# A change to a kernel

A Trainium2 kernel in Tile for eight cores. Each change is traced through the code before it is run; then its result is given, and at the end why.

## The inputs

From the reference program:

~~~python
kernel_name = 'mk_xattn_ffn_d1_seqx_r4_c6ec25'
~~~

The reference program's inputs, by name, type and shape, before any split over the cores:

~~~text
x: bfloat16 [16, 128, 256]
ctx_1024: bfloat16 [16, 128, 256]
L0_xattn_wqg: bfloat16 [256]
L0_xattn_bqg: bfloat16 [256]
L0_xattn_wkg: bfloat16 [256]
L0_xattn_bkg: bfloat16 [256]
L0_xattn_wvg: bfloat16 [256]
L0_xattn_bvg: bfloat16 [256]
L0_xattn_wql: bfloat16 [256]
L0_xattn_bql: bfloat16 [256]
L0_xattn_wkl: bfloat16 [256]
L0_xattn_bkl: bfloat16 [256]
L0_xattn_wvl: bfloat16 [256]
L0_xattn_bvl: bfloat16 [256]
L0_xattn_wp: bfloat16 [256]
L0_xattn_bp: bfloat16 [256]
L0_ffn_gate_w: bfloat16 [256, 8]
L0_ffn_w1: bfloat16 [8, 256, 1024]
L0_ffn_b1: bfloat16 [8, 1024]
L0_ffn_w2: bfloat16 [8, 1024, 256]
L0_ffn_b2: bfloat16 [8, 256]
~~~

## The kernel

This version passes the check below.

~~~python
from contextlib import ExitStack
import concourse.bass as bass
import concourse.tile as tile
from concourse import mybir
from concourse.libnrt import PhysicalAddress, get_dma_mask_from_physical, logical_to_physical_core_id
BF = mybir.dt.bfloat16
F16 = mybir.dt.float16
F32 = mybir.dt.float32
I32 = mybir.dt.int32
ALU = mybir.AluOpType
ACTF = mybir.ActivationFunctionType
AX = mybir.AxisListType
ET = mybir.EngineType
def input_shard_spec():
    ax = ("core_a", "core_b", "hbm")
    return {
        "x": (ax, None, None),
        "ctx_1024": (ax, None, None),
        "L0_ffn_w1": (None, None, "hbm"),
        "L0_ffn_b1": (None, "hbm"),
        "L0_ffn_w2": (None, "hbm", None),
    }
def kernel(tc, ins, outs):
    nc = tc.nc
    P = 128
    NW = (5, 2, 6, 8, 6, 10)
    x, ctx, out = ins["x"], ins["ctx_1024"], outs[0]
    L = lambda n: ins["L0_xattn_" + n]
    row = lambda ap: ap[:].unsqueeze(0)
    V, A, G, T, S = nc.vector, nc.scalar, nc.gpsimd, nc.tensor, nc.sync
    with (
        tc.sbuf_pool(name="const", bufs=1) as cp,
        tc.sbuf_pool(name="wk", bufs=1) as wp,
        tc.sbuf_pool(name="wgt", bufs=1) as wg,
        tc.sbuf_pool(name="hp", bufs=2) as hp,
        tc.psum_pool(name="po_", bufs=2) as pp,
        tc.manual_schedule(engines={ET.PE, ET.Activation, ET.DVE, ET.Pool, ET.SP}),
        ExitStack() as late,
    ):
        early = ExitStack()
        pa = early.enter_context(tc.psum_pool(name="pa", bufs=3))
        ph = early.enter_context(tc.psum_pool(name="ph", bufs=3))
        def bank(shape, dt, name, pool=None):
            pool = pool or pa
            return pool.tile(shape, dt, name=name, tag="bank")
        xs = wp.tile([P, 2, 256], BF, name="xs")
        cs = wp.tile([P, 2, 256], BF, name="cs")
        wq = cp.tile([P, 2, 256], BF, name="wq")
        krow = cp.tile([P, 2, 2, 256], BF, name="krow")
        brow = cp.tile([P, 2, 256], BF, name="brow")
        vv = cp.tile([5, 256], BF, name="vv")
        wpr = cp.tile([1, 256], BF, name="wpr")
        gw = cp.tile([P, 2, 8], BF, name="gw")
        b1r = cp.tile([P, 128], BF, name="b1r")
        b2r = cp.tile([8, 256], BF, name="b2r")
        w1t = [wg.tile([P, 2, 512], BF, name=f"w1_{e}") for e in range(8)]
        w2t = [wg.tile([P, 4, 256], BF, name=f"w2_{e}") for e in range(8)]
        def load_w(i):
            e = i // 2
            if i % 2 == 0:
                S.dma_start(out=w1t[e][:], in_=ins["L0_ffn_w1"][e, :, :].rearrange("(k p) f -> p k f", p=P))
            else:
                S.dma_start(out=w2t[e][:], in_=ins["L0_ffn_w2"][e, :, :].rearrange("(t p) d -> p t d", p=P))
        vrow = lambda i: vv[i:i + 1, :]
        A.preload_act_table_set("natural_log_exp_and_others")
        S.dma_start(out=xs[:], in_=x[:, :, :].rearrange("b n c -> n b c"))
        A.dma_start(out=cs[:], in_=ctx[:, :, :].rearrange("b n c -> n b c"))
        bro = lambda n: row(L(n)).to_broadcast([P, 256])
        S.dma_start(out=krow[:, 0, 0, :], in_=bro("wkg"))
        A.dma_start(out=wq[:, 0, :], in_=bro("wqg"))
        S.dma_start(out=krow[:, 0, 1, :], in_=bro("wkl"))
        A.dma_start(out=wq[:, 1, :], in_=bro("wql"))
        S.dma_start(out=gw[:], in_=ins["L0_ffn_gate_w"][:, :].rearrange("(k p) e -> p k e", p=P))
        S.dma_start(out=wpr[:], in_=row(L("wp")))
        S.dma_start(out=vrow(0), in_=row(L("bp")))
        ident = cp.tile([P, P], BF, name="ident")
        V.memset(ident[:], 0.0)
        V.memset(b1r[:], 0.0)
        G.affine_select(out=ident[:], in_=ident[:], compare_op=ALU.not_equal, fill=1.0, base=0, pattern=[[-1, P]], channel_multiplier=1)
        for i, n in ((0, "bqg"), (1, "bql")):
            G.dma_start(out=brow[:, i, :], in_=bro(n))
        for i, n in ((0, "bkg"), (1, "bkl")):
            G.dma_start(out=krow[:, 1, i, :], in_=bro(n))
        for i, n in ((2, "wvl"), (4, "bvl")):
            G.dma_start(out=vrow(i), in_=row(L(n)))
        load_w(0)
        for i, n in ((1, "wvg"), (3, "bvg")):
            S.dma_start(out=vrow(i), in_=row(L(n)))
        for i in range(1, 3):
            load_w(i)
        S.dma_start(out=b1r[0:32, :], in_=ins["L0_ffn_b1"][:, :].rearrange("e (t f) -> (e t) f", f=128))
        load_w(3)
        load_w(4)
        S.dma_start(out=b2r[:], in_=ins["L0_ffn_b2"][:, :])
        for i in range(5, 10):
            load_w(i)
        tri = cp.tile([P, P], BF, name="tri")
        ones = cp.tile([P, P], BF, name="ones")
        tie = cp.tile([1, 2, 8], BF, name="tie")
        epsc = cp.tile([P, 1], F32, name="epsc")
        aTb = [wp.tile([P, 4, P], BF, name=f"aTb{b}") for b in range(2)]
        V.memset(ones[:], 1.0)
        step1 = cp.tile([P, 18], F32, name="step1")
        mskp = cp.tile([P, 2, 9], BF, name="mskp")
        msk = mskp[:, :, 0:8]
        V.memset(mskp[:], 0.0)
        V.memset(step1[:], 1.0)
        V.memset(step1[:, 8:9], 0.0)
        mcs = cp.tile([P, 19], BF, name="mcs")
        V.memset(mcs[:, 0:1], 0.0)
        V.memset(epsc[:], 1e-5)
        ci = wp.tile([1, 19], I32, name="ci")
        for i, c in enumerate((1, 2, 256)):
            V.memset(ci[0:1, i:i + 1], c)
        least = cp.tile([1, 2, 8], F32, name="least")
        V.memset(least[0:1, 0, :], 1.0)
        V.memset(least[0:1, 1, :], 0.0)
        cx = wp.tile([1, 16], I32, name="cx")
        gz = cp.tile([P, 2, 2, 2, 8], BF, name="gz")
        V.memset(gz[:], 0.0)
        for b in range(2):
            V.memset(aTb[b][:], 0.0)
        ctp = bank([P, 2, 2, 128], BF, "ctp")
        xtp = bank([P, 2, 2, 128], BF, "xtp")
        warm = [bank([P, 4, 128], F32, "warm0")]
        def keep_warm(n, wide=False):
            for _ in range(n):
                if wide:
                    T.matmul(warm[-1][:], lhsT=ones[:], rhs=ones[:].unsqueeze(1).to_broadcast([P, 4, 128]), start=True, stop=True)
                else:
                    T.matmul(warm[-1][:, 0, :], lhsT=ones[:], rhs=ones[:], start=True, stop=True)
        keep_warm(NW[0], True)
        yT = wp.tile([P, 2, 768], BF, name="yT")
        yP = wp.tile([P, 2, 768], BF, name="yP")
        yr = wp.tile([P, 2, 512], BF, name="yr")
        xo = wp.tile([P, 2, 768], BF, name="xo")
        xr = wp.tile([P, 2, 768], BF, name="xr")
        yl = [wp.tile([P, 2, 256], BF, name=f"yl{i}") for i in range(7)]
        y7 = wp.tile([P, 2, 768], BF, name="y7")
        for t in yl[0:4]:
            V.memset(t[:], 0.0)
        for t in yl[4:6]:
            A.copy(out=t[:], in_=aTb[0][:].rearrange("p (k a) n -> p k (a n)", k=2))
        st = wp.tile([P, 2, 6], F32, name="st")
        mv = wp.tile([P, 2, 2], F32, name="mv")
        rs = wp.tile([P, 2], F32, name="rs")
        q0 = wp.tile([P, 2, 256], BF, name="q0")
        qq = wp.tile([P, 2, 2, 256], BF, name="qq")
        kk = [wp.tile([P, 2, 256], BF, name=f"kk{b}") for b in range(2)]
        gmean = cp.tile([P, 8], F32, name="gmean")
        gwc = cp.tile([P, 2, 8], F32, name="gwc")
        wp2 = cp.tile([P, 2], F32, name="wp2")
        xT = wp.tile([P, 2, 2, 128], BF, name="xT")
        cT = wp.tile([P, 2, 2, 128], BF, name="cT")
        colp = bank([P, 12], F32, "colp", ph)
        for b in range(2):
            V.bn_stats(out=st[:, b, :], in_=xs[:, b, :])
            V.bn_aggr(out=mv[:, b, :], in_=st[:, b, :])
            A.activation(out=rs[:, b:b + 1], in_=mv[:, b, 1:2], func=ACTF.Ln, bias=epsc[:], scale=1.0)
            A.activation(out=rs[:, b:b + 1], in_=rs[:, b:b + 1], func=ACTF.Exp, scale=-0.5)
        def mk_kk(eng, b, g):
            eng.tensor_tensor(out=kk[b][:, g, :], in0=cs[:, b, :], in1=krow[:, 0, g, :], op=ALU.mult)
        def mk_q0(b):
            V.tensor_scalar(out=q0[:, b, :], in0=xs[:, b, :], scalar1=mv[:, b, 0:1], scalar2=rs[:, b:b + 1], op0=ALU.subtract, op1=ALU.mult)
        def mk_qq(b, g):
            V.tensor_tensor(out=qq[:, b, g, :], in0=q0[:, b, :], in1=wq[:, g, :], op=ALU.mult)
        mk_kk(G, 1, 0)
        mk_kk(V, 0, 0)
        mk_q0(0)
        mk_kk(V, 0, 1)
        mk_qq(0, 0)
        mk_qq(0, 1)
        mk_q0(1)
        mk_kk(V, 1, 1)
        mk_qq(1, 0)
        for h in range(2):
            for b in range(2):
                T.transpose(ctp[:, h, b, :], cs[:, b, h * 128:(h + 1) * 128], ident[:])
        for h in range(2):
            for b in range(2):
                T.transpose(xtp[:, h, b, :], xs[:, b, h * 128:(h + 1) * 128], ident[:])
        A.copy(out=cT[:], in_=ctp[:])
        A.copy(out=xT[:], in_=xtp[:])
        scs = [bank([P, 4, 64], F32, f"sc{b}", ph) for b in range(2)]
        begun = {}
        def sc_mm(b, bq, bk, gs=(0, 1), stop=False):
            for g in gs:
                for p in range(2):
                    for u in range(2):
                        c = p * 128 + u * 64
                        lt = brow[:, g, c:c + 64] if bq else qq[:, b, g, c:c + 64]
                        rt = krow[:, 1, g, c:c + 64] if bk else kk[b][:, g, c:c + 64]
                        T.matmul(scs[b][u * 64:(u + 1) * 64, g * 2 + p, :], lhsT=lt, rhs=rt, start=(b, u) not in begun, stop=(stop and g == 1 and p == 1), skip_group_check=True)
                        begun[b, u] = True
        mxs = [wp.tile([P, 2, 4], F32, name=f"mx{b}") for b in range(2)]
        def row_max(b):
            V.tensor_reduce(out=mxs[b][:, 0, :], in_=scs[b][:], axis=AX.X, op=ALU.max)
        def neg_max(b):
            V.tensor_scalar(out=mxs[b][:, 1, :], in0=mxs[b][:, 0, :], scalar1=-1.0 / 16.0, scalar2=None, op0=ALU.mult)
        a, c = (0,), (1,)
        keep_warm(NW[1])
        sc_mm(0, True, False)
        sc_mm(0, True, True, a)
        sc_mm(0, False, False, a)
        sc_mm(0, False, True, a)
        sc_mm(0, False, False, c)
        sc_mm(0, True, True, c)
        sc_mm(0, False, True, c, stop=True)
        row_max(0)
        mk_qq(1, 1)
        sc_mm(1, True, True)
        for h in range(2):
            T.matmul(colp[:, 8 + h:9 + h], lhsT=wpr[0:1, h * 128:(h + 1) * 128], rhs=ones[0:1, 0:1], start=True, stop=True)
        for k in range(2):
            T.matmul(colp[:, 0:8], lhsT=ones[:], rhs=gw[:, k, :], start=(k == 0), stop=(k == 1))
        sc_mm(1, True, False)
        for g in range(2):
            sc_mm(1, False, True, (g,))
            sc_mm(1, False, False, (g,), stop=True)
        colb = bank([P, 2, 6], BF, "colb", pp)
        b1c = cp.tile([P, 48], F32, name="b1c")
        for h in range(2):
            T.transpose(colb[:, h, 0:5], vv[:, h * 128:(h + 1) * 128], ident[0:5, 0:5])
        keep_warm(NW[2])
        neg_max(0)
        V.tensor_scalar(out=gmean[:], in0=colp[:, 0:8], scalar1=1.0 / 256.0, scalar2=None, op0=ALU.mult)
        V.tensor_scalar(out=wp2[:], in0=colp[:, 8:10], scalar1=2.0, scalar2=None, op0=ALU.mult)
        V.tensor_tensor(out=gwc[:], in0=gw[:], in1=gmean[:].unsqueeze(1).to_broadcast([P, 2, 8]), op=ALU.subtract)
        tiei = cp.tile([1, 2, 8], F32, name="tiei")
        G.iota(tiei[:], pattern=[[0, 2], [1, 8]], base=0, channel_multiplier=0, allow_small_or_imprecise_dtypes=True)
        G.tensor_scalar(out=tie[:], in0=tiei[:], scalar1=-1e-30, scalar2=None, op0=ALU.mult)
        gh = cp.tile([P, 2, 2, 8], BF, name="gh")
        gwp = cp.tile([P, 2, 8], F32, name="gwp")
        gph = cp.tile([P, 2, 2, 8], BF, name="gph")
        G.tensor_copy(out=gh[:, 0, :, :], in_=gwc[:])
        G.tensor_tensor(out=gh[:, 1, :, :], in0=gwc[:], in1=gh[:, 0, :, :], op=ALU.subtract)
        G.tensor_tensor(out=gwp[:], in0=gwc[:], in1=wp2[:].unsqueeze(2).to_broadcast([P, 2, 8]), op=ALU.mult)
        G.tensor_copy(out=gph[:, 0, :, :], in_=gwp[:])
        G.tensor_tensor(out=gph[:, 1, :, :], in0=gwp[:], in1=gph[:, 0, :, :], op=ALU.subtract)
        for u in range(2):
            G.tensor_copy(out=gz[u * 64:(u + 1) * 64, u, :, :, :], in_=gph[u * 64:(u + 1) * 64, :, :, :])
        w64 = cp.tile([P, 2, 2, 64], BF, name="w64")
        for p in range(2):
            V.tensor_scalar(out=w64[:, :, p, :], in0=ident[:].rearrange("k (u d) -> k u d", u=2), scalar1=wp2[:, p:p + 1], scalar2=None, op0=ALU.mult)
        vT = {(g, h): wp.tile([P, 2, 128], BF, name=f"vT{g}{h}") for g in range(2) for h in range(2)}
        exs = [wp.tile([P, 4, 64], F32, name=f"ex{b}") for b in range(2)]
        sms = [wp.tile([P, 4], F32, name=f"sm{b}") for b in range(2)]
        ats = [wp.tile([P, 4, 64], BF, name=f"at{b}") for b in range(2)]
        rcs = [wp.tile([P, 4], F32, name=f"r{b}") for b in range(2)]
        vcol = cp.tile([P, 2, 6], F32, name="vcol")
        bpc = cp.tile([P, 2], BF, name="bpc")
        def recip(b, js):
            V.reciprocal(out=rcs[b][:, js], in_=sms[b][:, js])
        def norm_a(b, js):
            V.tensor_tensor(out=ats[b][:, js, :], in0=exs[b][:, js, :], in1=rcs[b][:, js].unsqueeze(2).to_broadcast([P, 2, 64]), op=ALU.mult)
        ja, jb = slice(0, 2), slice(2, 4)
        def mk_vT(eng, g, h):
            eng.tensor_scalar(out=vT[g, h][:], in0=cT[:, h, :, :], scalar1=vcol[:, h, 1 + g:2 + g], scalar2=vcol[:, h, 3 + g:4 + g], op0=ALU.mult, op1=ALU.add)
        for j in range(4):
            A.activation(out=exs[0][:, j, :], in_=scs[0][:, j, :], func=ACTF.Exp, scale=1.0 / 16.0, bias=mxs[0][:, 1, j:j + 1], accum_out=sms[0][:, j:j + 1])
        row_max(1)
        V.tensor_copy(out=vcol[:, :, 0:5], in_=colb[:, :, 0:5])
        V.tensor_copy(out=bpc[:], in_=colb[:, :, 0])
        neg_max(1)
        for j in range(4):
            A.activation(out=exs[1][:, j, :], in_=scs[1][:, j, :], func=ACTF.Exp, scale=1.0 / 16.0, bias=mxs[1][:, 1, j:j + 1], accum_out=sms[1][:, j:j + 1])
        recip(0, ja)
        mk_vT(V, 0, 0)
        norm_a(0, ja)
        recip(0, jb)
        mk_vT(V, 1, 1)
        norm_a(0, jb)
        recip(1, ja)
        norm_a(1, ja)
        recip(1, jb)
        norm_a(1, jb)
        mk_vT(G, 0, 1)
        mk_vT(G, 1, 0)
        iotap1 = cp.tile([P, 512], F16, name="iotap1")
        G.affine_select(out=tri[:], in_=ones[:], compare_op=ALU.is_ge, fill=0.0, base=0, pattern=[[1, P]], channel_multiplier=-1)
        G.iota(iotap1[:], pattern=[[1, 512]], base=1, channel_multiplier=0, allow_small_or_imprecise_dtypes=True)
        for t in (xo, xr):
            G.memset(t[:, :, 512:768], 0.0)
        zps = bank([P, 2, 8], F32, "zps", ph)
        def z_pre():
            T.matmul(zps[:], lhsT=ones[0:1, :], rhs=tie[:], start=True, stop=False, skip_group_check=True)
            for b in range(2):
                for p in range(2):
                    for l in range(2):
                        T.matmul(zps[:, b, :], lhsT=xT[:, p, b, :], rhs=gh[:, l, p, :], start=False, stop=False, skip_group_check=True)
            for p in range(2):
                for l in range(2):
                    T.matmul(zps[:], lhsT=bpc[:, p:p + 1].to_broadcast([P, P]), rhs=gh[:, l, p, :].unsqueeze(1).to_broadcast([P, 2, 8]), start=False, stop=False, skip_group_check=True)
        pos = []
        def po_pre(b):
            po = bank([P, 256], F32, f"po{b}", pp)
            T.matmul(po[:], lhsT=ident[:], rhs=xs[:, b, :], start=True, stop=False, skip_group_check=True)
            T.matmul(po[:], lhsT=ones[0:1, :], rhs=vv[0:1, :], start=False, stop=False, skip_group_check=True)
            pos.append(po)
        po_pre(0)
        po_pre(1)
        z_pre()
        keep_warm(NW[3])
        wps, whi = [None] * 2, [None] * 2
        atps = [[None] * 2 for _ in range(2)]
        def w_mm(b):
            wps[b] = bank([P, 4, 2, 8], F32, f"wps{b}")
            for j in range(4):
                for u in range(2):
                    T.matmul(wps[b][u * 64:(u + 1) * 64, j, :, :], lhsT=ats[b][:, j, :], rhs=gz[:, u, :, j % 2, :], start=(j == 0), stop=(j == 3), skip_group_check=True)
        def tr_mm(b):
            atps[b] = [bank([P, 4, 64], F32, f"atp{b}{u}", (pa, ph)[b]) for u in range(2)]
            for j in range(4):
                for u in range(2):
                    sl = slice(u * 64, (u + 1) * 64)
                    T.matmul(atps[b][u][sl, j, :], lhsT=ats[b][:, j, :], rhs=w64[:, u, j % 2, :], start=True, stop=True)
        def a_ev(b):
            if b == 0:
                A.copy(out=aTb[b][0:64, :, 0:64], in_=atps[b][0][0:64, :, :])
            else:
                V.tensor_copy(out=aTb[b][0:64, :, 0:64], in_=atps[b][0][0:64, :, :])
            A.copy(out=aTb[b][64:128, :, 64:128], in_=atps[b][1][64:128, :, :])
        def w_ev(b):
            whi[b] = wp.tile([P, 4, 8], BF, name=f"whi{b}")
            with nc.allow_low_precision(reason="sum of two fp32, rounded once"):
                V.tensor_reduce(out=whi[b][:], in_=wps[b][:].rearrange("p j l e -> p j e l"), axis=AX.X, op=ALU.add)
        def z_mm(b):
            for j in range(4):
                g, p = j // 2, j % 2
                T.matmul(zps[:, b, :], lhsT=vT[g, p][:, b, :], rhs=whi[b][:, j, :], start=False, stop=(j == 3), skip_group_check=True)
        def po_mm(b):
            for p in range(2):
                for g in range(2):
                    T.matmul(pos[b][:, p * 128:(p + 1) * 128], lhsT=vT[g, p][:, b, :], rhs=aTb[b][:, g * 2 + p, :], start=False, stop=(p == 1 and g == 1), skip_group_check=True)
        m8 = wp.tile([P, 2, 8], F32, name="m8")
        st2 = wp.tile([P, 2, 6], F32, name="st2")
        mv2 = wp.tile([P, 2, 2], F32, name="mv2")
        rs2 = wp.tile([P, 2], F32, name="rs2")
        nmr = wp.tile([P, 2], F32, name="nmr")
        xn = wp.tile([P, 2, 256], BF, name="xn")
        tr_mm(0)
        w_mm(0)
        a_ev(0)
        w_ev(0)
        tr_mm(1)
        w_mm(1)
        po_mm(0)
        a_ev(1)
        w_ev(1)
        po_mm(1)
        z_mm(0)
        z_mm(1)
        cum = bank([P, 48], F32, "cum")
        gp = bank([P, 4, 8], F32, "gp")
        warm.append(bank([P, 4, 128], F32, "warm1"))
        groups = ((1,), (2,), (3,), (4,), (5,), (6,), (7,))
        slot = {r: (g, i) for g, rs_ in enumerate(groups) for i, r in enumerate(rs_)}
        mine = wp.tile([P, 2, 256], BF, name="mine")
        every = [wp.tile([P, len(rs_), 512], BF, name=f"every{g}") for g, rs_ in enumerate(groups)]
        with tc.collective(replica_groups=[list(range(8))], shared_outs=[xr[:], cx[:], yr[:]] + [t[:] for t in every], sems=4 + len(groups)) as cc:
            xsems, ysem, csem = cc.sems[0:2], cc.sems[2], cc.sems[3]
            def to_peer(sem, moves):
                for arm in tc.SwitchCoreId([ET.Pool], n=128):
                    me, peer = (logical_to_physical_core_id(arm.logical ^ i, arm.node_id_4, trn_type="TRN2") for i in (0, 1))
                    pa_ = PhysicalAddress.from_phys(peer, node_id=arm.node_id_4)
                    mask = get_dma_mask_from_physical(me, peer)
                    assert bin(mask).count("1") == 16
                    for dst, src in moves:
                        cc.remote_dma(dst, src, remote_sem=sem, pid=pa_.pnc, routing_id=pa_.rid, dma_engine_mask=mask)
            V.bn_stats(out=st2[:, 0, :], in_=pos[0][:])
            V.bn_aggr(out=mv2[:, 0, :], in_=st2[:, 0, :])
            T.matmul(cum[:, 0:32], lhsT=b1r[0:32, :], rhs=ident[0:32, 0:32], start=True, stop=False, skip_group_check=True)
            for k in range(2):
                T.matmul(cum[:, 32 + 8 * k:40 + 8 * k], lhsT=b2r[:, k * 128:(k + 1) * 128], rhs=ident[0:8, 0:8], start=False, stop=(k == 1), skip_group_check=True)
            def rstd(b):
                A.activation(out=rs2[:, b:b + 1], in_=mv2[:, b, 1:2], func=ACTF.Ln, bias=epsc[:], scale=1.0)
                A.activation(out=rs2[:, b:b + 1], in_=rs2[:, b:b + 1], func=ACTF.Exp, scale=-0.5)
            rstd(0)
            for b in range(2):
                V.max(out=m8[:, b, :], in_=zps[:, b, :])
            for b in range(2):
                V.tensor_scalar(out=mskp[:, b, 0:8], in0=zps[:, b, :], scalar1=m8[:, b, 1:2], scalar2=None, op0=ALU.is_ge)
            V.tensor_tensor_scan(out=mcs[:, 1:19], data0=step1[:], data1=mskp[:].rearrange("p b e -> p (b e)"), initial=0.0, op0=ALU.mult, op1=ALU.add)
            def norm_x(b):
                V.scalar_tensor_tensor(out=nmr[:, b:b + 1], in0=mv2[:, b, 0:1], scalar=-1.0, in1=rs2[:, b:b + 1], op0=ALU.mult, op1=ALU.mult)
                A.activation(out=xn[:, b, :], in_=pos[b][:], func=ACTF.Identity, scale=rs2[:, b:b + 1], bias=nmr[:, b:b + 1])
            norm_x(0)
            A.copy(out=b1c[:], in_=cum[:])
            V.bn_stats(out=st2[:, 1, :], in_=pos[1][:])
            keep_warm(NW[4])
            for b in range(2):
                T.matmul(gp[:, 1 + b, :], lhsT=tri[:], rhs=mskp[:, b, 0:8], start=(b == 0), stop=False, skip_group_check=True)
            T.matmul(gp[:, 2, :], lhsT=ones[:], rhs=mskp[:, 0, 0:8], start=False, stop=False, skip_group_check=True)
            for b in range(2):
                T.matmul(gp[:, 1:4, :], lhsT=ones[:], rhs=mcs[:, 9 * b:9 * b + 8].unsqueeze(1).to_broadcast([P, 3, 8]), start=False, stop=False, skip_group_check=True)
            for b in range(2):
                T.matmul(gp[:, 0, :], lhsT=ones[:], rhs=mskp[:, b, 0:8], start=False, stop=(b == 1), skip_group_check=True)
            keep_warm(NW[5])
            pm = wp.tile([P, 2, 8], F32, name="pm")
            V.tensor_tensor(out=pm[:], in0=gp[:, 1:3, :], in1=msk, op=ALU.mult)
            V.bn_aggr(out=mv2[:, 1, :], in_=st2[:, 1, :])
            rstd(1)
            G.memset(yl[6][:], 0.0)
            g8 = wp.tile([P, 2, 8], F32, name="g8")
            for b in range(2):
                V.max(out=g8[:, b, :], in_=pm[:, b, :])
            V.scalar_tensor_tensor(out=ci[0:1, 3:19].rearrange("p (a e) -> p a e", a=2), in0=gp[0:1, 0:4:3, :], scalar=512.0, in1=least[:], op0=ALU.min, op1=ALU.max)
            to_peer(csem, [(cx[:], ci[0:1, 3:19])])
            gate = wp.tile([1, 2, 8], I32, name="gate")
            S.dma_start(out=gate[:, 0, :], in_=ci[0:1, 11:19])
            load_w(10)
            load_w(11)
            pc = [[wp.tile([P, 512], BF, name=f"p{c}_{b}") for b in range(2)] for c in range(2)]
            for b in range(2):
                for c in range(2):
                    V.tensor_scalar(out=pc[c][b][:], in0=iotap1[:], scalar1=g8[:, b, c:c + 1], scalar2=None, op0=ALU.is_equal)
                    if (b, c) == (0, 0):
                        norm_x(1)
            A.preload_act_table(ACTF.Gelu)
            og = wp.tile([P, 2, 8], F32, name="og")
            s1 = wp.tile([P, 2], F32, name="s1")
            sg = wp.tile([P, 2], F32, name="sg")
            pb = wp.tile([P, 512], BF, name="pb")
            V.tensor_tensor(out=pb[:], in0=pc[0][1][:], in1=pc[1][1][:], op=ALU.add)
            for b in range(2):
                V.scalar_tensor_tensor(out=og[:, b, :], in0=zps[:, b, :], scalar=m8[:, b, 0:1], in1=pm[:, b, :], op0=ALU.is_ge, op1=ALU.mult)
            V.tensor_reduce(out=s1[:], in_=og[:], axis=AX.X, op=ALU.max)
            V.tensor_tensor(out=sg[:], in0=s1[:], in1=g8[:, :, 0], op=ALU.is_equal)
            cst, regs = {}, {0: {}, 1: {}}
            base = {0: 0, 1: 8}
            why = "counts of 256 tokens, each expert at most once per token"
            engs = (("pe", T, ET.PE), ("act", A, ET.Activation), ("dve", V, ET.DVE))
            def load_counts(own, key, eng, et):
                if key == "dve":
                    src = ci[0:1, 0:19] if own == 0 else cx[0:1, 0:16]
                    _, v = nc.values_load_multi_w_load_instructions(src, engines=[et], min_val=0, max_val=512, skip_runtime_bounds_check_because="clamped to 512")
                    offs[own, key], v = v[-8:], [nc.s_assert_within(i, 1, 256, skip_runtime_bounds_check_because=why) for i in v[:-8]]
                else:
                    src = ci[0:1, 0:11] if own == 0 else cx[0:1, 0:8]
                    _, v = nc.values_load_multi_w_load_instructions(src, engines=[et], min_val=1, max_val=256, skip_runtime_bounds_check_because=why)
                if own == 0:
                    cst[key], v = v[0:3], v[3:]
                r1, r2, r256 = cst[key]
                un = (r1, r1)
                shp = [[(r1, n), un if key == "pe" else (r256, r2), un, un] for n in v]
                sets = [(key, base[own], shp)]
                if key == "pe":
                    sets.append(("pe0", base[own] + 16, [[(0, n), un, un, un] for n in v]))
                if key == "act" or (key, own) == ("dve", 0):
                    sets.append((key + "1", base[own] + 16, [[(r1, n), un, un, un] for n in v]))
                for k, b0, sh in sets:
                    rg = regs[own][k] = [eng.shape_register(b0 + i) for i in range(8)]
                    for i in (0, 1):
                        eng.move_shape(rg[4 * i:4 * i + 4], sh[4 * i:4 * i + 4])
            offs = {}
            def load_offs(own, key, et):
                src = ci[0:1, 11:19] if own == 0 else cx[0:1, 8:16]
                _, v = nc.values_load_multi_w_load_instructions(src, engines=[et], min_val=0, max_val=512, skip_runtime_bounds_check_because="clamped to 512")
                offs[own, key] = v
            for i in (1, 2):
                load_counts(0, *engs[i])
            cc.wait_inc(csem, 16, acquire=[cx[:]])
            load_counts(1, *engs[1])
            dz = wp.tile([P, 2], F32, name="dz")
            G.tensor_tensor(out=dz[:], in0=m8[:, :, 0], in1=m8[:, :, 1], op=ALU.subtract)
            G.tensor_tensor(out=dz[:], in0=dz[:], in1=rs2[:], op=ALU.mult)
            G.memset(y7[:, :, 256:512], 0.0)
            G.tensor_scalar(out=sg[:], in0=sg[:], scalar1=2.0, scalar2=1.0, op0=ALU.mult, op1=ALU.subtract)
            th = wp.tile([P, 2], F32, name="th")
            wsl = wp.tile([P, 2, 2], F32, name="wsl")
            ths = wp.tile([P, 2], F32, name="ths")
            dg = [[wp.tile([P, P], BF, name=f"dg{c}{b}") for b in range(2)] for c in range(2)]
            hTs, pws, ys, xls = {}, {}, {}, {}
            NO = 2
            seq = [(0, e) for e in range(NO)] + [(1, e) for e in range(8)] + [(0, e) for e in range(NO, 8)]
            PL = NO + 7
            def prep(v):
                o, e = seq[v]
                if e == 0:
                    xls[v] = (xo, xr)[o]
                    return
                xls[v] = hp.tile([P, 2, 256], BF, name="xl", bufs=6)
                V.tensor_copy(out=xls[v][:], in_=(xo, xr)[o][:, :, bass.ds(offs[o, "dve"][e], 256)])
            def fc1(v):
                o, e = seq[v]
                hTs[v] = hp.tile([P, 4, 256], BF, name="hT", bufs=4)
                rp, ra = regs[o]["pe"][e], regs[o]["act"][e]
                for f2 in range(2):
                    hb = bank([P, 2, 256], F32, "hb", eps[f2])
                    for i in range(2):
                        f = 2 * f2 + i
                        c = e * 4 + f
                        if f2 == 0:
                            T.matmul(hb[:, i, :].shape_from_register(rp), lhsT=b1r[:], rhs=ident[:, c:c + 1].to_broadcast([P, 256]).shape_from_register(regs[o]["pe0"][e]),
                                     start=(i == 0), stop=False, skip_group_check=True)
                        for k in range(2):
                            T.matmul(hb[:, i, :].shape_from_register(rp), lhsT=w1t[e][:, k, f * 128:(f + 1) * 128],
                                     rhs=xls[v][:, k, 0:256].shape_from_register(rp), start=(f2 == 1 and i == 0 and k == 0), stop=(k == 1), skip_group_check=True)
                    if f2 == 0:
                        A.activation(out=hTs[v][:, 0:2, :].shape_from_register(ra), in_=hb[:].shape_from_register(ra), func=ACTF.Gelu)
                    else:
                        r1 = regs[o]["act1"][e]
                        for i in range(2):
                            A.activation(out=hTs[v][:, 2 + i, :].shape_from_register(r1), in_=hb[:, i, :].shape_from_register(r1), func=ACTF.Gelu, bias=b1c[:, e * 4 + 2 + i:e * 4 + 3 + i])
            def fc2(v):
                o, e = seq[v]
                rp, rd = regs[o]["pe"][e], regs[o]["dve"][e]
                yb = bank([P, 2, 256], F32, "yb", eps[v % 2])
                for f in range(4):
                    for k in range(2):
                        T.matmul(yb[:, k, :].shape_from_register(rp), lhsT=w2t[e][:, f, k * 128:(k + 1) * 128],
                                 rhs=hTs[v][:, f, :].shape_from_register(rp), start=(f == 0 and k == 0), stop=(f == 3), skip_group_check=True)
                y = yl[6 if v == 14 else v % 6]
                if o == 0:
                    rd = regs[0]["dve1"][e]
                    for k in range(2):
                        V.tensor_scalar(out=y[:, k, :].shape_from_register(rd), in0=yb[:, k, :].shape_from_register(rd), scalar1=b1c[:, 32 + 8 * k + e:33 + 8 * k + e], scalar2=None, op0=ALU.add)
                else:
                    V.tensor_copy(out=y[:].shape_from_register(rd), in_=yb[:].shape_from_register(rd))
            def put(v):
                o, e = seq[v]
                eng, key = (V, "dve") if v > PL - 3 else (G, "pool")
                eng.tensor_copy(out=(y7 if v == 15 else (yT, yP)[o])[:, :, bass.ds(offs[o, key][e], 256)], in_=yl[6 if v == 14 else v % 6][:])
            def ptp(q):
                pt = bank([P, 256], F32, "ptp", eps[(q + 1) % 2])
                for b in range(2):
                    for c in range(2):
                        T.matmul(pt[:, b * 128:(b + 1) * 128], lhsT=pc[c][b][:, q * 128:(q + 1) * 128], rhs=dg[c][b][:], start=(b == 0 and c == 0), stop=(c == 1), skip_group_check=True)
                pws[q] = wp.tile([P, 256], BF, name=f"pw{q}")
                A.copy(out=pws[q][:], in_=pt[:])
            yps = {}
            def y_ev(q):
                ys[q] = wp.tile([P, 256], BF, name=f"y{q}")
                if q == 2:
                    V.tensor_copy(out=ys[q][:], in_=yps[q][:])
                else:
                    A.copy(out=ys[q][:], in_=yps[q][:])
            def trans_r(q):
                yps[q] = y01[:, q, :] if q < 2 else bank([P, 256], F32, "yp", eps[q % 2])
                for k in range(2):
                    T.matmul(yps[q][:, k * 128:(k + 1) * 128], lhsT=yr[:, k, q * 128:(q + 1) * 128], rhs=ident[:], start=(q != 1 and k == 0), stop=False, skip_group_check=True)
            def trans(q, y=yT):
                for k in range(2):
                    T.matmul(yps[q][:, k * 128:(k + 1) * 128], lhsT=y[:, k, q * 128:(q + 1) * 128], rhs=ident[:], start=False, stop=(k == 1 and (q == 1 or y is y7)), skip_group_check=True)
            def comb_mm(q, bs=(0, 1)):
                for b in bs:
                    T.matmul(pos[b][:], lhsT=pws[q][:, b * 128:(b + 1) * 128], rhs=ys[q][:], start=False, stop=(q == 3), skip_group_check=True)
            load_offs(0, "pool", ET.Pool)
            gx = [[bank([P, 256], F32, f"gx{i}{k}", (ph, pa)[i]) for k in range(2)] for i in range(2)]
            for n, (b, p) in enumerate(((0, pc[0][0]), (0, pc[1][0]), (1, pb))):
                if n == 2:
                    load_counts(0, *engs[0])
                for i in range(2):
                    for k in range(2):
                        T.matmul(gx[i][k][:], lhsT=xn[:, b, k * 128:(k + 1) * 128], rhs=p[:, i * 256:(i + 1) * 256], start=(n == 0), stop=(n == 2))
            load_counts(1, *engs[0])
            for i in range(2):
                V.tensor_copy(out=xo[:, 0, i * 256:(i + 1) * 256], in_=gx[i][0][:])
                A.copy(out=xo[:, 1, i * 256:(i + 1) * 256], in_=gx[i][1][:])
            A.activation(out=th[:], in_=dz[:], func=ACTF.Tanh, scale=0.5)
            early.close()
            eps = [late.enter_context(tc.psum_pool(name=f"ep{i}", bufs=3)) for i in range(2)]
            S.dma_start(out=gate[:, 1, :], in_=xo[0:1, 1, 496:512].bitcast(I32))
            for i in range(12, 16):
                load_w(i)
            prep(0)
            fc1(0)
            for i in range(2):
                to_peer(xsems[i], [(xr[:, k, i * 256:(i + 1) * 256], xo[:, k, i * 256:(i + 1) * 256]) for k in range(2)])
            for i in range(2):
                cc.wait_inc(xsems[i], 32, acquire=[xr[:, :, i * 256:(i + 1) * 256]])
            load_offs(1, "pool", ET.Pool)
            G.memset(yT[:, :, 256:512], 0.0)
            G.tensor_tensor(out=ths[:], in0=th[:], in1=sg[:], op=ALU.mult)
            for c in range(2):
                G.tensor_scalar(out=wsl[:, :, c], in0=ths[:], scalar1=0.5 - c, scalar2=0.5, op0=ALU.mult, op1=ALU.add)
            load_counts(1, *engs[2])
            prep(1)
            for v in (2, 3, 4):
                prep(v)
            ahead = {PL - 1: PL + 1, PL: PL + 1}
            nxt = 1
            for v in range(16):
                while nxt <= min(15, ahead.get(v, v + 2)):
                    fc1(nxt)
                    nxt += 1
                if v == 15:
                    y01 = bank([P, 2, 256], F32, "y01", eps[0])
                    for q in range(2):
                        trans_r(q)
                if v == 15:
                    put(14)
                fc2(v)
                if v < 12:
                    put(v)
                if v + 5 < 16:
                    prep(v + 5)
                if v < 2:
                    for b in range(2):
                        V.tensor_scalar(out=dg[v][b][:], in0=ident[:], scalar1=wsl[:, b, v:v + 1], scalar2=None, op0=ALU.mult)
                if 12 < v < 15:
                    put(v - 1)
                if v == 15:
                    put(15)
                    for q in (2, 3):
                        trans_r(q)
                    for q in range(4):
                        trans(q)
                    for q in range(2):
                        y_ev(q)
                if 3 < v < 8:
                    ptp(v - 4)
                if v == PL:
                    to_peer(ysem, [(yr[:, k, :], yP[:, k, 0:512]) for k in range(2)])
                    cc.wait_inc(ysem, 32, acquire=[yr[:]])
            for q in (2, 3):
                trans(q, y7)
            for q in (2, 3):
                y_ev(q)
            for q in range(2):
                comb_mm(q)
            for b in range(2):
                for q in (2, 3):
                    comb_mm(q, (b,))
            V.tensor_copy(out=mine[:, 0, :], in_=pos[0][:])
            A.copy(out=mine[:, 1, :], in_=pos[1][:])
            for arm in tc.SwitchCoreId([ET.Pool, ET.SP, ET.Activation], n=128):
                r = arm.logical % 8
                phys = [logical_to_physical_core_id(arm.logical - r + i, arm.node_id_4, trn_type="TRN2") for i in range(8)]
                if r == 0:
                    far = {0: 0, 4: 1, 6: 2, 2: 4}
                    order = sorted(range(1, 8), key=lambda i: (far[(phys[i] ^ phys[0]) & 6] + 2 * (phys[i] & 1) * (phys[i] // 2 != phys[0] // 2), i))
                    gs = [(slot[i][0], (i,)) for i in order]
                    for g, rs_ in gs:
                        cc.wait_inc(cc.sems[4 + g], sum(bin(get_dma_mask_from_physical(phys[i], phys[0])).count("1") for i in rs_), acquire=[every[g][:]])
                    S.dma_start(out=out[0:2, :, :].rearrange("b n c -> n b c"), in_=mine[:])
                    for n, (g, rs_) in enumerate(gs):
                        (A, S)[n % 2].dma_start(out=out[2 * rs_[0]:2 * rs_[-1] + 2, :, :].rearrange("q n c -> n q c"),
                                                in_=every[g][:].rearrange("p r (b c) -> p (r b) c", b=2))
                else:
                    pa_ = PhysicalAddress.from_phys(phys[0], node_id=arm.node_id_4)
                    g, i = slot[r]
                    cc.remote_dma(every[g][:, i, :], mine[:].rearrange("p b c -> p (b c)"), remote_sem=cc.sems[4 + g], pid=pa_.pnc, routing_id=pa_.rid,
                                  dma_engine_mask=get_dma_mask_from_physical(phys[r], phys[0]))
~~~

## The check

Each version is built for the chip and then run in the instruction-level simulator with its race detector on. The run must end, and the outputs must be finite and agree with the reference within bounds. A version can fail by a data race, a semaphore race, a deadlock, NaN or inf, wrong values, a read of memory that it has not written, or a refusal by the build. The simulator fills memory that was never written with NaN and refuses most reads of bytes that still belong to an earlier tile. Tile gives a tile its slot at its first write; tiles of one tag take their slots in the order in which the code first writes them, while other ready work may be reordered; a deadlock over slots is found when the kernel is built.

## Change 1, to the kernel above

~~~diff
--- before.py
+++ after.py
@@ -52,7 +52,7 @@
         wpr = cp.tile([1, 256], BF, name="wpr")
         gw = cp.tile([P, 2, 8], BF, name="gw")
         b1r = cp.tile([P, 128], BF, name="b1r")
-        b2r = cp.tile([8, 256], BF, name="b2r")
+        b2r = cp.tile([P, 256], BF, name="b2r")
         w1t = [wg.tile([P, 2, 512], BF, name=f"w1_{e}") for e in range(8)]
         w2t = [wg.tile([P, 4, 256], BF, name=f"w2_{e}") for e in range(8)]
         def load_w(i):
@@ -76,6 +76,7 @@
         ident = cp.tile([P, P], BF, name="ident")
         V.memset(ident[:], 0.0)
         V.memset(b1r[:], 0.0)
+        V.memset(b2r[:], 0.0)
         G.affine_select(out=ident[:], in_=ident[:], compare_op=ALU.not_equal, fill=1.0, base=0, pattern=[[-1, P]], channel_multiplier=1)
         for i, n in ((0, "bqg"), (1, "bql")):
             G.dma_start(out=brow[:, i, :], in_=bro(n))
@@ -91,7 +92,7 @@
         S.dma_start(out=b1r[0:32, :], in_=ins["L0_ffn_b1"][:, :].rearrange("e (t f) -> (e t) f", f=128))
         load_w(3)
         load_w(4)
-        S.dma_start(out=b2r[:], in_=ins["L0_ffn_b2"][:, :])
+        S.dma_start(out=b2r[0:8, :], in_=ins["L0_ffn_b2"][:, :])
         for i in range(5, 10):
             load_w(i)
         tri = cp.tile([P, P], BF, name="tri")
@@ -218,7 +219,7 @@
             sc_mm(1, False, True, (g,))
             sc_mm(1, False, False, (g,), stop=True)
         colb = bank([P, 2, 6], BF, "colb", pp)
-        b1c = cp.tile([P, 48], F32, name="b1c")
+        b1c = cp.tile([P, 32], F32, name="b1c")
         for h in range(2):
             T.transpose(colb[:, h, 0:5], vv[:, h * 128:(h + 1) * 128], ident[0:5, 0:5])
         keep_warm(NW[2])
@@ -350,7 +351,7 @@
         po_mm(1)
         z_mm(0)
         z_mm(1)
-        cum = bank([P, 48], F32, "cum")
+        cum = bank([P, 32], F32, "cum")
         gp = bank([P, 4, 8], F32, "gp")
         warm.append(bank([P, 4, 128], F32, "warm1"))
         groups = ((1,), (2,), (3,), (4,), (5,), (6,), (7,))
@@ -369,9 +370,7 @@
                         cc.remote_dma(dst, src, remote_sem=sem, pid=pa_.pnc, routing_id=pa_.rid, dma_engine_mask=mask)
             V.bn_stats(out=st2[:, 0, :], in_=pos[0][:])
             V.bn_aggr(out=mv2[:, 0, :], in_=st2[:, 0, :])
-            T.matmul(cum[:, 0:32], lhsT=b1r[0:32, :], rhs=ident[0:32, 0:32], start=True, stop=False, skip_group_check=True)
-            for k in range(2):
-                T.matmul(cum[:, 32 + 8 * k:40 + 8 * k], lhsT=b2r[:, k * 128:(k + 1) * 128], rhs=ident[0:8, 0:8], start=False, stop=(k == 1), skip_group_check=True)
+            T.matmul(cum[:], lhsT=b1r[0:32, :], rhs=ident[0:32, 0:32], start=True, stop=True)
             def rstd(b):
                 A.activation(out=rs2[:, b:b + 1], in_=mv2[:, b, 1:2], func=ACTF.Ln, bias=epsc[:], scale=1.0)
                 A.activation(out=rs2[:, b:b + 1], in_=rs2[:, b:b + 1], func=ACTF.Exp, scale=-0.5)
@@ -422,10 +421,6 @@
             sg = wp.tile([P, 2], F32, name="sg")
             pb = wp.tile([P, 512], BF, name="pb")
             V.tensor_tensor(out=pb[:], in0=pc[0][1][:], in1=pc[1][1][:], op=ALU.add)
-            for b in range(2):
-                V.scalar_tensor_tensor(out=og[:, b, :], in0=zps[:, b, :], scalar=m8[:, b, 0:1], in1=pm[:, b, :], op0=ALU.is_ge, op1=ALU.mult)
-            V.tensor_reduce(out=s1[:], in_=og[:], axis=AX.X, op=ALU.max)
-            V.tensor_tensor(out=sg[:], in0=s1[:], in1=g8[:, :, 0], op=ALU.is_equal)
             cst, regs = {}, {0: {}, 1: {}}
             base = {0: 0, 1: 8}
             why = "counts of 256 tokens, each expert at most once per token"
@@ -446,7 +441,7 @@
                 sets = [(key, base[own], shp)]
                 if key == "pe":
                     sets.append(("pe0", base[own] + 16, [[(0, n), un, un, un] for n in v]))
-                if key == "act" or (key, own) == ("dve", 0):
+                if key == "act":
                     sets.append((key + "1", base[own] + 16, [[(r1, n), un, un, un] for n in v]))
                 for k, b0, sh in sets:
                     rg = regs[own][k] = [eng.shape_register(b0 + i) for i in range(8)]
@@ -459,13 +454,14 @@
                 offs[own, key] = v
             for i in (1, 2):
                 load_counts(0, *engs[i])
+            for b in range(2):
+                V.scalar_tensor_tensor(out=og[:, b, :], in0=zps[:, b, :], scalar=m8[:, b, 0:1], in1=pm[:, b, :], op0=ALU.is_ge, op1=ALU.mult)
             cc.wait_inc(csem, 16, acquire=[cx[:]])
             load_counts(1, *engs[1])
             dz = wp.tile([P, 2], F32, name="dz")
             G.tensor_tensor(out=dz[:], in0=m8[:, :, 0], in1=m8[:, :, 1], op=ALU.subtract)
             G.tensor_tensor(out=dz[:], in0=dz[:], in1=rs2[:], op=ALU.mult)
             G.memset(y7[:, :, 256:512], 0.0)
-            G.tensor_scalar(out=sg[:], in0=sg[:], scalar1=2.0, scalar2=1.0, op0=ALU.mult, op1=ALU.subtract)
             th = wp.tile([P, 2], F32, name="th")
             wsl = wp.tile([P, 2, 2], F32, name="wsl")
             ths = wp.tile([P, 2], F32, name="ths")
@@ -506,17 +502,15 @@
                 o, e = seq[v]
                 rp, rd = regs[o]["pe"][e], regs[o]["dve"][e]
                 yb = bank([P, 2, 256], F32, "yb", eps[v % 2])
+                if o == 0:
+                    for k in range(2):
+                        T.matmul(yb[:, k, :].shape_from_register(rp), lhsT=b2r[:, k * 128:(k + 1) * 128], rhs=ident[:, e:e + 1].to_broadcast([P, 256]).shape_from_register(regs[o]["pe0"][e]),
+                                 start=(k == 0), stop=False, skip_group_check=True)
                 for f in range(4):
                     for k in range(2):
                         T.matmul(yb[:, k, :].shape_from_register(rp), lhsT=w2t[e][:, f, k * 128:(k + 1) * 128],
-                                 rhs=hTs[v][:, f, :].shape_from_register(rp), start=(f == 0 and k == 0), stop=(f == 3), skip_group_check=True)
-                y = yl[6 if v == 14 else v % 6]
-                if o == 0:
-                    rd = regs[0]["dve1"][e]
-                    for k in range(2):
-                        V.tensor_scalar(out=y[:, k, :].shape_from_register(rd), in0=yb[:, k, :].shape_from_register(rd), scalar1=b1c[:, 32 + 8 * k + e:33 + 8 * k + e], scalar2=None, op0=ALU.add)
-                else:
-                    V.tensor_copy(out=y[:].shape_from_register(rd), in_=yb[:].shape_from_register(rd))
+                                 rhs=hTs[v][:, f, :].shape_from_register(rp), start=(o == 1 and f == 0 and k == 0), stop=(f == 3), skip_group_check=True)
+                V.tensor_copy(out=yl[6 if v == 14 else v % 6][:].shape_from_register(rd), in_=yb[:].shape_from_register(rd))
             def put(v):
                 o, e = seq[v]
                 eng, key = (V, "dve") if v > PL - 3 else (G, "pool")
@@ -571,11 +565,14 @@
                 cc.wait_inc(xsems[i], 32, acquire=[xr[:, :, i * 256:(i + 1) * 256]])
             load_offs(1, "pool", ET.Pool)
             G.memset(yT[:, :, 256:512], 0.0)
+            G.tensor_scalar(out=sg[:], in0=sg[:], scalar1=2.0, scalar2=1.0, op0=ALU.mult, op1=ALU.subtract)
             G.tensor_tensor(out=ths[:], in0=th[:], in1=sg[:], op=ALU.mult)
             for c in range(2):
                 G.tensor_scalar(out=wsl[:, :, c], in0=ths[:], scalar1=0.5 - c, scalar2=0.5, op0=ALU.mult, op1=ALU.add)
             load_counts(1, *engs[2])
             prep(1)
+            V.tensor_reduce(out=s1[:], in_=og[:], axis=AX.X, op=ALU.max)
+            V.tensor_tensor(out=sg[:], in0=s1[:], in1=g8[:, :, 0], op=ALU.is_equal)
             for v in (2, 3, 4):
                 prep(v)
             ahead = {PL - 1: PL + 1, PL: PL + 1}
~~~

### Trace

1. The diff hunk by hunk.
- `b2r` grows from 8 to 128 partitions, 256 bf16 columns. It gains a V memset, and its DMA now targets `b2r[0:8, :]`.
- `b1c` and `cum` shrink from 48 to 32 columns, and the two `b2r` matmuls into `cum[:, 32..48]` go.
- The `og` loop, the `s1` reduce and the `sg` compare leave their place after `pb`. `og` goes after the own-count loads.
- The register set `dve1` goes.
- `G.tensor_scalar(out=sg ...)` moves from after the `y7` memset to just before the `ths` product.
- `fc2` adds two `b2r` matmuls for o == 0, changes the start flag, and evacuates every `yb` with one `tensor_copy`.
- `V.tensor_reduce(out=s1)` and `V.tensor_tensor(out=sg)` land after `prep(1)`.

2. `b2r`. The memset covers all 128 partitions and the DMA then overwrites rows 0 to 7. The DMA is later in the code and names the same tile, so the write-after-write is tracked and the DMA waits. The cost is nil in space: a tile of 8 partitions already reserves its bytes on all 128, so 512 bytes per partition stay 512. Rows 8 to 127 hold zeros, so a full-height contraction reads no unwritten byte.

3. `b1c` at 32 columns. Which reads remain? `fc1` reads column `e * 4 + 2 + i`, at most 7*4+3 = 31. The reads at `32 + 8 * k + e` sat in the removed branch of `fc2`. `A.copy(out=b1c[:], in_=cum[:])` now has 32 columns on both sides, and the one matmul into `cum` has 32 output columns, a start and a stop. The shapes agree.

4. The `fc2` matmuls, at v = 0 (o = 0, e = 0). `lhsT=b2r[:, k*128:(k+1)*128]` is [128, 128]; the moving operand is `ident[:, 0:1]` broadcast, shaped by `pe0` as step 0, count n. Column e of the identity picks row e of `b2r`, so `yb[:, k, 0:n]` gets b2 of expert e for output half k.
- k = 0 has start=True and clears the bits over the bank; k = 1 has start False, finds clear bits and overwrites. The `w2t` matmuls then have start False, since `o == 1` is false, and accumulate. The Trainium skill states this behaviour on its PSUM page: the first matmul clears the bits of the whole bank, and later ones overwrite where clear and add where set.
- At v = 2 (o = 1, e = 0) no bias matmul is issued and the f = 0, k = 0 matmul starts. At v = 15 (o = 0, e = 7) the trip is like the first, with row 7.
- `pe0` exists for both owners, since `load_counts` makes it whenever key is "pe".

5. The evacuation. `V.tensor_copy(out=yl[...].shape_from_register(rd), in_=yb[:].shape_from_register(rd))` uses the `dve` shape `[(r1, n), (r256, r2), un, un]`: two runs of n at a step of 256. That is the region which the matmuls wrote, k = 0 and 1, columns 0 to n-1. The `dve` set is made for own 0 at base 0 and own 1 at base 8, and `dve1` has no reader left. For a count of zero `least` clamps to 1. The output index `6 if v == 14 else v % 6` equals the one `put` reads. Sound.

6. `og` moved past the own-count loads. It reads `zps`, in pool `ph` with three slots. The order of first writes there is `colp`, `sc0`, `sc1`, `zps`, `atp10`, `atp11`, `gx00`, `gx01`. `gx00` is the seventh and at worst takes the slot of the fourth, `zps`, and waits for the last `zps` read. Can V be stuck before `og`? On V it follows `pb` and the register loads from `ci`, which V itself wrote. None of these waits for `gx`, and the V copies out of `gx` are later in code. The slot is freed and no cycle arises.

7. `s1` moved after `prep(1)`. Its input `og` was written by V long before, and `g8` too. No Pool result is needed by `V.tensor_reduce(out=s1)`; it is preceded on V by `load_counts(1, *engs[2])`, which needs `cx`, already acquired with `csem`. This does not hang.

8. `sg`, by far the more delicate move. Who writes it before its first read? In the new code order:
- `sg = wp.tile([P, 2], F32, name="sg")`, with no write.
- `G.tensor_scalar(out=sg[:], in0=sg[:], scalar1=2.0, ...)`, right after `G.memset(yT[:, :, 256:512], 0.0)`.
- `G.tensor_tensor(out=ths[:], in0=th[:], in1=sg[:], op=ALU.mult)` and the two `wsl` writes.
- `load_counts(1, *engs[2])`, `prep(1)`.
- `V.tensor_tensor(out=sg[:], in0=s1[:], in1=g8[:, :, 0], op=ALU.is_equal)`.
Is there another write of `sg` between the tile call and the Pool read? The compare after `pb` was the only one, and it is removed there. Nothing else names `sg`.

9. Could the engines' separate queues rescue it, with V's compare running before Pool's read? Dependencies are recorded as instructions are traced, in code order. The Pool read comes first, so it has no producer to wait for; the V compare comes later and, writing bytes that Pool reads and writes, waits for Pool. Pool's instruction is also the first write of `sg`, so it is what gives the tile its slot, and its `in0` is those very bytes. Under every schedule Pool reads 8 bytes per partition which no instruction has written under that tile. The placing of the V lines does not help, since after them no instruction reads `sg`.

10. What follows if the read went on? NaN, or an older tile's bytes, would give `ths`, then `wsl`, then `dg[v][b]` at v = 0 and 1, the `ptp` weights and the combined output. So the fault reaches the result; it is not confined to dead data.

11. Remaining places: the removed `cum` matmuls carried no semaphore wait written by hand, and the added PE matmuls in `fc2` write a `yb` bank that V reads only after the tracked stop, one tile and tracked edges.

12. Weighing. The bias rework in `fc2` holds up. The one fault is certain on every schedule: the Pool affine on `sg` precedes its only producer. The first thing met is the read of never-written memory itself, ahead of the NaN downstream. A refusal by the builder for a read before the first write is a lesser possibility. The expected result is a failure by an uninitialised read of `sg`.

Verdict before the run: it reads memory that it has not written, or goes out of bounds (chance of passing: 3 in 100).

### Result

The version read memory that it had not written, or went out of bounds.

~~~text
concourse.bass_interp.WorkerFailure: Worker process crashed during simulation: 3 (exit code 1), 4 (exit code 1), 5 (exit code 1), 6 (exit code 1), 8 (exit code 1)
Worker 3 raised RuntimeError: Attempt to read data for sbuf tensor sg_726 (id: 119) accessed memory that's uninitialized
(The other workers' errors are in this exception's `raised`, and on stderr.)
~~~

## Trying a fix

Steps 8 and 9 found this fault: the uninitialized `sg_726` of worker 3 is the `sg` that Pool's affine reads. The repair must put the compare, with its `s1` reduce, ahead of that affine; there both still follow the `gx` copies on V.

~~~diff
--- before.py
+++ after.py
@@ -566,4 +566,6 @@
             load_offs(1, "pool", ET.Pool)
             G.memset(yT[:, :, 256:512], 0.0)
+            V.tensor_reduce(out=s1[:], in_=og[:], axis=AX.X, op=ALU.max)
+            V.tensor_tensor(out=sg[:], in0=s1[:], in1=g8[:, :, 0], op=ALU.is_equal)
             G.tensor_scalar(out=sg[:], in0=sg[:], scalar1=2.0, scalar2=1.0, op0=ALU.mult, op1=ALU.subtract)
             G.tensor_tensor(out=ths[:], in0=th[:], in1=sg[:], op=ALU.mult)
@@ -572,6 +574,4 @@
             load_counts(1, *engs[2])
             prep(1)
-            V.tensor_reduce(out=s1[:], in_=og[:], axis=AX.X, op=ALU.max)
-            V.tensor_tensor(out=sg[:], in0=s1[:], in1=g8[:, :, 0], op=ALU.is_equal)
             for v in (2, 3, 4):
                 prep(v)
~~~

V writes `sg` from `s1` and `g8` first, Pool then rewrites it and forms `ths`, each by a tracked edge. V's two lines need only `og` and `g8`, both its own earlier results, so Pool's new wait closes no cycle. No tile or count changes. The remaining risk is a second fault that the crash hid, most likely in the reworked `fc2` bias, whose shapes match those of `fc1`. A pass is expected. Chance of passing: 92 in 100.

The patched version passed the check.

The patched version passes, which confirms that the missing producer was the fault; it was not run on a chip. The patch cures it and adds only the order that the data needs. It gives up the change's place for the reduce and compare, behind `load_counts(1, *engs[2])` and `prep(1)`. By the code, moving the Pool lines on `sg`, `ths` and `wsl` below the compare should serve too. The `b2r` and `og` hunks ran only together.

## Why change 1 failed

The rule is that an in-place update must stand after its producer in the code, since Tile takes dependencies in that order. It rests on the code and the message together. In the kernel above, the compare stood well before the affine, so Pool waited for V and `sg` held the 0/1 flag before it was scaled to plus or minus one.

A chip would be harmed too (not run): by the code, leftover bytes would go through `ths` and `wsl` into `dg` and the combine weights, and the later compare reaches no reader.

The trace in hindsight. The forecast of the trace was right. Step 8 decided it by listing every line that names `sg` in code order; step 9 showed that separate queues give no rescue.

One detail of step 6 is false. It lists the first writes in `ph` as `colp`, `sc0`, `sc1`, which is the order of the `bank` calls. In the code the `sc_mm(0, ...)` matmuls and `sc_mm(1, True, True)` come before the first matmul into `colp`, so the order is `sc0`, `sc1`, `colp`. `zps` is still the fourth and `gx00` the seventh, so the conclusion of the step does not change.

Step 6 also allows for slots that rotate ("takes the slot of the fourth"), which is a guess. That there is no cycle rests as well on V needing no `gx` before `og`, which the code shows.

The patched version keeps the `b2r` matmuls, the single `tensor_copy` and the moved `og`, and it passes, so for the simulator these parts work together. Step 7 judged the reduce behind `load_counts(1, *engs[2])`; in the patched version it stands ahead of that load, so this run does not test that place.

To carry over. When a change moves a read of a tile (an in-place update is one) or the write that produces its bytes, on one engine or on two, list every line naming that tile in code order: under Tile the read must come after its producer in the text, since a later producer is ordered behind the read.
